# A change to a kernel

A Trainium2 kernel in Tile for eight cores. Each change is traced through the code before it is run; then its result is given, and at the end why.

## The inputs

From the reference program:

~~~python
kernel_name = 'mk_prb_d1_jaxref_r8_4fb7e9'
~~~

The reference program's inputs, by name, type and shape, before any split over the cores:

~~~text
L0_attn_x: bfloat16 [1, 2048, 128]
L0_attn_w_qkv: bfloat16 [3072, 128]
L0_attn_w_fproj: bfloat16 [64, 32]
L0_attn_b_fproj: bfloat16 [64]
L0_attn_w_out: bfloat16 [128, 1024]
L0_attn_b_out: bfloat16 [128]
L0_ffn_w_router: bfloat16 [8, 128]
L0_ffn_w_gate: bfloat16 [256, 128]
L0_ffn_w_down: bfloat16 [8, 128, 256]
~~~

## The kernel

This version passes the check below.

~~~python
import numpy as np
import ml_dtypes
from concourse import mybir
import concourse.bass as bass
from concourse.libnrt import PhysicalAddress
from concourse.replica_groups import get_dma_mask_from_physical, logical_to_physical_core_id
F = mybir.ActivationFunctionType
A = mybir.AluOpType
AX = mybir.AxisListType
BF = mybir.dt.bfloat16
F32 = mybir.dt.float32
N = 2048
D = 128
NT = 16
HD = 64
NE = 8
CAP = 320
EPS = 1e-5
def input_shard_spec():
    return {}
def _tables():
    bf = ml_dtypes.bfloat16
    pos = (np.arange(128)[None, :] * NT + np.arange(NT)[:, None]).reshape(-1).astype(np.float32)
    freqs = (10000.0 ** (-np.arange(0, HD, 2, dtype=np.float32) / HD)).astype(np.float32)
    ang = (pos[None, :] * freqs[:, None]).astype(np.float64)
    cos = np.repeat(np.cos(ang), 2, axis=0)
    sin = np.repeat(np.sin(ang), 2, axis=0)
    cs = np.stack([np.tile(cos, (2, 1)), np.tile(sin, (2, 1))], axis=1)
    ff = np.arange(1, 17, dtype=np.float64)
    fa = pos[None, :].astype(np.float64) * ff[:, None]
    four = np.concatenate([np.sin(fa), np.cos(fa), np.ones((1, N))], axis=0)
    ident = np.eye(128)
    tri = np.triu(np.ones((128, 128)), 1)
    return cs.astype(bf), four.astype(bf), np.concatenate([ident, tri], axis=1).astype(bf)
def _peers(arm):
    first = arm.logical - arm.logical % 8
    phys = [logical_to_physical_core_id(first + r, arm.node_id_4) for r in range(8)]
    return arm.logical % 8, arm.pa.phys, phys
def kernel(tc, ins, outs):
    nc = tc.nc
    x = ins["L0_attn_x"]
    wqkv = ins["L0_attn_w_qkv"]
    wf = ins["L0_attn_w_fproj"]
    bfp = ins["L0_attn_b_fproj"]
    wout = ins["L0_attn_w_out"]
    bout = ins["L0_attn_b_out"]
    wr = ins["L0_ffn_w_router"]
    wg = ins["L0_ffn_w_gate"]
    wd = ins["L0_ffn_w_down"]
    out = outs[0]
    cs_np, four_np, cm_np = _tables()
    cs_d = nc.inline_tensor(cs_np, name="rope_cs")
    four_d = nc.inline_tensor(four_np, name="fourier")
    cm_d = nc.inline_tensor(cm_np, name="cmats")
    PE, ACT = mybir.EngineType.PE, mybir.EngineType.Activation
    DVE, POOL = mybir.EngineType.DVE, mybir.EngineType.Pool
    with (
        tc.sbuf_pool(name="const", bufs=1) as cp,
        tc.sbuf_pool(name="work", bufs=2) as wk,
        tc.psum_pool(name="ps", bufs=2) as ps,
    ):
        nc.scalar.preload_act_table_set("natural_log_exp_and_others")
        log = []
        S = [ps.tile([128, 2, 512], F32, tag=f"s{k}", bufs=1, name=f"s{k}") for k in range(3)]
        O = ps.tile([128, 2, 512], F32, tag="o", bufs=1, name="o")
        turn = [0]
        def slot(dt=F32):
            t = S[turn[0] % 3]
            turn[0] += 1
            return t if dt == F32 else t[:].bitcast(dt)
        xt = cp.tile([128, 9, D], BF, name="xt")
        xb = cp.tile([128, 2, D], BF, name="xb")
        xv = x[0, :, :].rearrange("(p i) d -> p i d", i=NT)
        cm = cp.tile([128, 256], BF, name="cm")
        ident = cm[:, 0:128]
        tri = cm[:, 128:256]
        wqk = cp.tile([128, 3, D], BF, name="wqk")
        cs = cp.tile([128, 2, N], BF, name="cs")
        four = cp.tile([33, N], BF, name="four")
        wfs = cp.tile([64, 32], BF, name="wfs")
        wft = cp.tile([33, 128], BF, name="wft")
        wos = cp.tile([128, 8, D], BF, name="wos")
        wgs = cp.tile([128, 2, D], BF, name="wgs")
        wrs = cp.tile([8, D], BF, name="wrs")
        wds = cp.tile([128, NE, 256], BF, name="wds")
        bo = cp.tile([128, D], BF, name="bo")
        def ldx(c):
            nc.sync.dma_start(out=xt[:, 4 * c : 4 * c + 4, :], in_=xv[:, 4 * c : 4 * c + 4, :])
        def ldcs(c, q=nc.sync):
            q.dma_start(out=cs[:, :, 512 * c : 512 * c + 512], in_=cs_d[:, :, 512 * c : 512 * c + 512])
        ldx(0)
        apid = nc.scalar.partition_id()
        nc.scalar.dma_start(
            out=wqk[:],
            in_=wqkv[:, :].rearrange("(j o) d -> o j d", j=3)[bass.ds(apid * 128, 128), :, :],
        )
        nc.scalar.dma_start(out=xt[:, 8, :], in_=xv[:, bass.ds(apid + 8, 1), :].rearrange("p i d -> p (i d)"))
        ldx(1)
        nc.sync.dma_start(out=cm[:], in_=cm_d[:, :])
        ldcs(0)
        nc.sync.dma_start(out=wfs[:], in_=wf[:, :])
        nc.sync.dma_start(
            out=wft[32:33, :].rearrange("o (r d) -> o r d", r=2),
            in_=bfp[:].unsqueeze(0).unsqueeze(0).to_broadcast([1, 2, 64]),
        )
        nc.sync.dma_start(out=four[:], in_=four_d[:, :])
        ldcs(1)
        ldcs(2)
        ldcs(3)
        nc.sync.dma_start(out=wrs[:], in_=wr[:, :])
        nc.sync.dma_start(out=wgs[:], in_=wg[:, :].rearrange("(a o) d -> o a d", o=128))
        nc.sync.dma_start(out=wds[:], in_=wd[:, :, :].rearrange("e d h -> d e h"))
        spid = nc.sync.partition_id()
        nc.sync.dma_start(out=xb[:], in_=xv[:, bass.ds(spid * 2, 2), :])
        nc.sync.dma_start(out=bo[:], in_=bout[:].unsqueeze(0).to_broadcast([128, D]))
        nc.sync.dma_start(out=wos[:], in_=wout[:, :].rearrange("o (r d) -> o r d", d=128))
        vpid = nc.vector.partition_id()
        epsb = cp.tile([128, 1], F32, name="epsb")
        vaug = cp.tile([128, NT, 2, 65], BF, name="vaug")
        wT = cp.tile([128, 5, 128], BF, name="wT")
        st = cp.tile([128, 9, 6], F32, name="st")
        mv = cp.tile([128, 9, 2], F32, name="mv")
        rstd = cp.tile([128, 9], F32, name="rstd")
        xn = cp.tile([128, 9, D], BF, name="xn")
        xnT = cp.tile([128, N], BF, name="xnT")
        fenc = cp.tile([128, N], BF, name="fenc")
        qT = cp.tile([128, N], BF, name="qT")
        kT = cp.tile([128, N], BF, name="kT")
        recvA = cp.tile([128, 8, 256], BF, name="recvA")
        recvB = cp.tile([128, 8, 512], BF, name="recvB")
        resall = cp.tile([128, 8, 2, D], BF, name="resall")
        res = cp.tile([128, 2, D], BF, name="res")
        base = cp.tile([128, 2, D], F32, name="base")
        woT = cp.tile([128, 8, D], BF, name="woT")
        lgE = cp.tile([128, NT, NE], F32, name="lgE")
        comb = cp.tile([128, NT, NE], F32, name="comb")
        wrT = cp.tile([128, NE], BF, name="wrT")
        wgT = cp.tile([128, 256], BF, name="wgT")
        wdT = cp.tile([128, 2, NE, D], BF, name="wdT")
        nc.vector.memset(epsb[:], EPS)
        nc.gpsimd.memset(vaug[:, :, :, 64:65], 1.0)
        warm = cp.tile([128, 512], BF, name="warm")
        nc.vector.memset(warm[:], 0.0)
        nc.gpsimd.memset(resall[:].rearrange("p r j d -> p (r j d)").bitcast(F32), 0.0)
        nc.gpsimd.memset(recvA[:].rearrange("p r c -> p (r c)").bitcast(F32), 0.0)
        nc.gpsimd.memset(recvB[:].rearrange("p r c -> p (r c)").bitcast(F32), 0.0)
        def stats(c):
            for i in range(4 * c, 4 * c + 4):
                nc.vector.bn_stats(st[:, i, :], xt[:, i, :])
            for i in range(4 * c, 4 * c + 4):
                nc.vector.bn_aggr(mv[:, i, :], st[:, i, :])
        def rs(i0, i1):
            sl = slice(i0, i1)
            lv = wk.tile([128, i1 - i0], F32, name=f"lv{i1 - i0}")
            nc.scalar.activation(lv[:], mv[:, sl, 1], F.Ln, bias=epsb[:])
            nc.scalar.activation(rstd[:, sl], lv[:], F.Exp, scale=-0.5)
        def norm(i, eng):
            eng.tensor_scalar(
                xn[:, i, :], xt[:, i, :], mv[:, i, 0:1], rstd[:, i : i + 1], op0=A.subtract, op1=A.mult
            )
        def xtr_mm(dst, c):
            for j in range(4):
                nc.tensor.transpose(dst[:, 128 * j : 128 * j + 128], xn[:, 4 * c + j, :], ident)
        def fe_mm(dst, c):
            nc.tensor.matmul(dst, wft[:], four[:, 512 * c : 512 * c + 512], start=True, stop=True)
        def proj(ps_ap, j, sl):
            nc.tensor.matmul(ps_ap, wT[:, j, :], xnT[:, sl], start=True, stop=True)
        def rope_u(c, j, dst):
            sl = slice(512 * c, 512 * c + 512)
            pa = slot()
            proj(pa[:, 0, :], j, sl)
            proj(pa[:, 1, :], 3 + j, sl)
            t1 = wk.tile([128, 512], BF, name="t1")
            nc.vector.tensor_tensor(out=t1[:], in0=pa[:, 0, :], in1=cs[:, 0, sl], op=A.mult)
            t2 = wk.tile([128, 512], BF, name="t2")
            nc.vector.tensor_tensor(out=t2[:], in0=pa[:, 1, :], in1=cs[:, 1, sl], op=A.mult)
            t3 = wk.tile([128, 512], BF, name="t3")
            nc.vector.tensor_tensor(out=t3[:], in0=t1[:], in1=fenc[:, sl], op=A.add)
            nc.vector.tensor_tensor(out=dst[:, sl], in0=t3[:], in1=t2[:], op=A.add)
        def v_mm(dst, c):
            for j in range(4):
                i = 4 * c + j
                nc.tensor.matmul(
                    dst[:, 128 * j : 128 * j + 128], xnT[:, 128 * i : 128 * i + 128], wT[:, 2, :], start=True, stop=True
                )
        def v_out(src, c, copy):
            copy(vaug[:, 4 * c : 4 * c + 4, :, 0:64], src.rearrange("p (i h d) -> p i h d", i=4, h=2))
        def vproj(*cs_):
            pv = slot()
            for k, c in enumerate(cs_):
                v_mm(pv[:, k, :], c)
            for k, c in enumerate(cs_):
                v_out(pv[:, k, :], c, nc.vector.tensor_copy)
        BLOCKS = [(0, 4), (4, 4), (8, 4), (12, 2), (14, 1), (15, 1)]
        with (
            tc.collective(
                replica_groups=[list(range(8))], shared_outs=[recvA[:], recvB[:], resall[:], xnT[:, 1024:2048]], sems=6
            ) as cc,
            tc.manual_schedule(engines={PE, ACT, DVE, POOL}),
        ):
            sem_a, sem_r, sem_b, sem_x = cc.sems[0], cc.sems[1], cc.sems[2:5], cc.sems[5]
            def warmup(dst, n):
                for _ in range(n):
                    nc.tensor.matmul(dst, warm[:, 0:128], warm[:], start=True, stop=True)
            def bn(i):
                nc.vector.bn_stats(st[:, i, :], xt[:, i, :])
            def ag(i):
                nc.vector.bn_aggr(mv[:, i, :], st[:, i, :])
            def tt(out, in0, in1, op):
                nc.vector.tensor_tensor(out=out, in0=in0, in1=in1, op=op)
            warmup(O[:, 0, :], 8)
            for i in range(4):
                bn(i)
            for i in range(4):
                ag(i)
            rs(0, 4)
            for i in range(4, 7):
                bn(i)
            tw = slot(BF)[:, 0, :]
            x1 = slot(BF)
            tx, tf = x1[:, 0, :], x1[:, 1, :]
            for j in range(3):
                nc.tensor.transpose(tw[:, 128 * j : 128 * j + 128], wqk[:, j, :], ident)
            nc.tensor.transpose(tf[0:32, 0:64], wfs[:], ident[0:64, 0:64])
            warmup(O[:, 0, :], 1)
            for i in range(4):
                norm(i, nc.vector)
            nc.scalar.copy(wT[:, 0:3, :], tw[:, 0:384].rearrange("p (j d) -> p j d", j=3))
            src = tw[:, 0:256].rearrange("p (g i two) -> p g i two", g=4, two=2)
            dst = wT[:, 3:5, :].rearrange("p j (h two i) -> p (j h) two i", h=2, two=2)
            nc.scalar.mul(dst[:, :, 0, :], src[:, :, :, 1], -1.0)
            nc.scalar.copy(dst[:, :, 1, :], src[:, :, :, 0])
            xtr_mm(tx, 0)
            bn(7)
            bn(8)
            nc.vector.tensor_copy(xnT[:, 0:512], tx[:, 0:512])
            for i in range(4, 9):
                ag(i)
            for r in range(2):
                nc.vector.tensor_copy(wft[0:32, 64 * r : 64 * r + 64], tf[0:32, 0:64])
            rs(4, 9)
            pb = slot()
            pa = slot()
            proj(pa[:, 0, :], 0, slice(0, 512))
            proj(pb[:, 0, :], 3, slice(0, 512))
            proj(pa[:, 1, :], 1, slice(0, 512))
            proj(pb[:, 1, :], 4, slice(0, 512))
            fe_mm(O[:, 0, :], 0)
            v_mm(O[:, 1, :], 0)
            x1 = slot()
            warmup(x1[:, 1, :], 4)
            qb = wk.tile([128, 512], BF, name="qb", bufs=1)
            kb = wk.tile([128, 512], BF, name="kb", bufs=1)
            nc.scalar.copy(qb[:], pb[:, 0, :])
            nc.scalar.copy(kb[:], pb[:, 1, :])
            nc.scalar.copy(fenc[:, 0:512], O[:, 0, :])
            v_out(O[:, 1, :], 0, nc.scalar.copy)
            for i in range(6, 9):
                norm(i, nc.gpsimd)
            c1, c2, c3 = (cp.tile([128, 512], BF, name=f"c{k}") for k in range(3))
            d1, d2, d3 = (cp.tile([128, 512], BF, name=f"d{k}") for k in range(3))
            ka, kz = slice(0, 128), slice(128, 512)
            tt(c1[:], pa[:, 0, :], cs[:, 0, 0:512], A.mult)
            tt(d1[:, ka], pa[:, 1, ka], cs[:, 0, ka], A.mult)
            for i in range(4, 6):
                norm(i, nc.vector)
            tt(c2[:], qb[:], cs[:, 1, 0:512], A.mult)
            tt(d2[:, ka], kb[:, ka], cs[:, 1, ka], A.mult)
            tt(c3[:], c1[:], c2[:], A.add)
            tt(d3[:, ka], d1[:, ka], d2[:, ka], A.add)
            tt(qT[:, 0:512], c3[:], fenc[:, 0:512], A.add)
            tt(kT[:, ka], d3[:, ka], fenc[:, ka], A.add)
            tt(d1[:, kz], pa[:, 1, kz], cs[:, 0, kz], A.mult)
            tx = x1[:].bitcast(BF)[:, 0, :]
            xtr_mm(tx, 1)
            nc.vector.tensor_copy(xnT[:, 512:1024], tx[:, 0:512])
            tt(d2[:, kz], kb[:, kz], cs[:, 1, kz], A.mult)
            tt(d3[:, kz], d1[:, kz], d2[:, kz], A.add)
            tt(kT[:, kz], d3[:, kz], fenc[:, kz], A.add)
            def qk(b, t):
                i0, n = BLOCKS[b]
                k = 4 // n
                s = slot()
                for j in range(k):
                    for h in range(2):
                        kt = k * t + j
                        nc.tensor.matmul(
                            s[:, h, 128 * n * j : 128 * n * (j + 1)],
                            kT[64 * h : 64 * h + 64, 128 * kt : 128 * kt + 128],
                            qT[64 * h : 64 * h + 64, 128 * i0 : 128 * (i0 + n)],
                            start=True,
                            stop=True,
                        )
                p = wk.tile([128, 2, 512], BF, name="p", bufs=14)
                nc.scalar.activation(p[:], s[:], F.Exp, scale=0.125)
                return p
            def av(o, b, p, t):
                i0, n = BLOCKS[b]
                k = 4 // n
                for j in range(k):
                    kt = k * t + j
                    for h in range(2):
                        for u in range(n):
                            c = (j * n + u) * 128
                            nc.tensor.matmul(
                                o[:, h, 65 * u : 65 * u + 65],
                                p[:, h, c : c + 128],
                                vaug[:, kt, h, :],
                                start=(kt == 0 and u == 0),
                                stop=(kt == NT - 1),
                                skip_group_check=True,
                            )
            def finish_dve(b, o):
                i0, n = BLOCKS[b]
                rec = wk.tile([128, 2, n], F32, name=f"rec{n}")
                on = wk.tile([128, n, 2, 64], BF, name=f"on{n}")
                ov = o[:, :, 0 : 65 * n].rearrange("p h (u e) -> p h u e", e=65)
                nc.vector.reciprocal(rec[:], ov[:, :, :, 64])
                nc.vector.tensor_tensor(
                    out=on[:].rearrange("p u h d -> p h u d"),
                    in0=ov[:, :, :, 0:64],
                    in1=rec[:].unsqueeze(3).to_broadcast([128, 2, n, 64]),
                    op=A.mult,
                )
                return on
            def finish_pe(b, on):
                i0, n = BLOCKS[b]
                to = slot(BF)[:, 0, :]
                for u in range(n):
                    nc.tensor.transpose(
                        to[:, 128 * u : 128 * u + 128], on[:, u, :, :].rearrange("p h d -> p (h d)"), ident
                    )
                if b < 3:
                    oT = wk.tile([128, 512], BF, name="oT")
                    dst = oT[:]
                else:
                    c0 = 128 * (i0 - 12)
                    dst = recvB[:, 0, c0 : c0 + 128 * n]
                nc.vector.tensor_copy(dst, to[:, 0 : 128 * n])
                for arm in tc.SwitchCoreId([POOL]):
                    me, here, phys = _peers(arm)
                    if b < 3:
                        for half in range(2):
                            to_r = 2 * b + half
                            if to_r == me:
                                nc.gpsimd.tensor_copy(recvA[:, me, :], oT[:, 256 * half : 256 * half + 256])
                                inc = sum(
                                    get_dma_mask_from_physical(phys[r], here).bit_count() for r in range(8) if r != me
                                )
                                cc.wait_inc(sem_a, inc, acquire=[recvA[:]])
                            else:
                                pa = PhysicalAddress.from_phys(phys[to_r], node_id=arm.node_id_4)
                                cc.remote_dma(
                                    recvA[:, me, :],
                                    oT[:, 256 * half : 256 * half + 256],
                                    remote_sem=sem_a,
                                    pid=pa.pnc,
                                    routing_id=pa.rid,
                                    dma_engine_mask=get_dma_mask_from_physical(here, phys[to_r]),
                                )
                    elif me == 0:
                        inc = sum(get_dma_mask_from_physical(phys[r], here).bit_count() for r in range(1, 8))
                        cc.wait_inc(sem_b[b - 3], inc, acquire=[recvB[:, :, c0 : c0 + 128 * n]])
                    else:
                        pa = PhysicalAddress.from_phys(phys[0], node_id=arm.node_id_4)
                        cc.remote_dma(
                            recvB[:, me, c0 : c0 + 128 * n],
                            dst,
                            remote_sem=sem_b[b - 3],
                            pid=pa.pnc,
                            routing_id=pa.rid,
                            dma_engine_mask=get_dma_mask_from_physical(here, phys[0]),
                        )
            ov_out = out[0, :, :].rearrange("(p i) d -> p i d", i=NT)
            def project_own():
                pp = slot()[:, 0, :]
                for u in range(2):
                    for r in range(8):
                        nc.tensor.matmul(
                            pp[:, 128 * u : 128 * u + 128],
                            recvA[:, r, 128 * u : 128 * u + 128],
                            woT[:, r, :],
                            start=(r == 0),
                            stop=(r == 7),
                        )
                nc.vector.tensor_tensor(
                    out=res[:], in0=pp[:, 0:256].rearrange("p (u d) -> p u d", u=2), in1=base[:], op=A.add
                )
                for arm in tc.SwitchCoreId([POOL]):
                    me, here, phys = _peers(arm)
                    if me == 0:
                        nc.gpsimd.tensor_copy(resall[:, 0, :, :], res[:])
                        inc = sum(get_dma_mask_from_physical(phys[r], here).bit_count() for r in range(1, 8))
                        cc.wait_inc(sem_r, inc, acquire=[resall[:]])
                    else:
                        pa = PhysicalAddress.from_phys(phys[0], node_id=arm.node_id_4)
                        cc.remote_dma(
                            resall[:, me, :, :],
                            res[:],
                            remote_sem=sem_r,
                            pid=pa.pnc,
                            routing_id=pa.rid,
                            dma_engine_mask=get_dma_mask_from_physical(here, phys[0]),
                        )
                nc.sync.dma_start(out=ov_out[:, 0:12, :], in_=resall[:, 0:6, :, :].rearrange("p r j d -> p (r j) d"))
            def project(b):
                i0, n = BLOCKS[b]
                c0 = 128 * (i0 - 12)
                pp = slot()[:, 0, :]
                for u in range(n):
                    for r in range(8):
                        nc.tensor.matmul(
                            pp[:, 128 * u : 128 * u + 128],
                            recvB[:, r, c0 + 128 * u : c0 + 128 * u + 128],
                            woT[:, r, :],
                            start=(r == 0),
                            stop=(r == 7),
                        )
                fo = wk.tile([128, n, D], BF, name=f"fo{n}")
                nc.vector.tensor_tensor(
                    out=fo[:],
                    in0=pp[:, 0 : 128 * n].rearrange("p (u d) -> p u d", u=n),
                    in1=resall[:].rearrange("p r j d -> p (r j) d")[:, i0 : i0 + n, :],
                    op=A.add,
                )
                nc.sync.dma_start(out=ov_out[:, i0 : i0 + n, :], in_=fo[:])
            rt = {}
            def r_weights():
                tr = slot(BF)[:, 0, :]
                nc.tensor.transpose(tr[:, 0:8], wrs[:], ident[0:8, 0:8])
                for a in range(2):
                    nc.tensor.transpose(tr[:, 128 + 128 * a : 256 + 128 * a], wgs[:, a, :], ident)
                nc.vector.tensor_copy(wrT[:], tr[:, 0:8])
                nc.vector.tensor_copy(wgT[:], tr[:, 128:384])
            lg = cp.tile([128, NT, NE], F32, name="lg")
            mx = [cp.tile([128, NT], F32, name=f"m{k}") for k in range(2)]
            sel = cp.tile([128, NT, NE], BF, name="sel")
            eqs = [cp.tile([128, NT, NE], BF, name=f"eq{k}") for k in range(2)]
            rank = cp.tile([128, NE], BF, name="rank")
            for e in range(NE):
                nc.gpsimd.memset(rank[:, e : e + 1], float(NE - e))
            lg2 = cp.tile([128, NT, NE], F32, name="lg2")
            fmx = [cp.tile([128, NT], BF, name=f"fm{k}") for k in range(2)]
            def first_max(k, cur):
                eq, bc = eqs[k], [128, NT, NE]
                tt(eq[:], cur[:], mx[k][:].unsqueeze(2).to_broadcast(bc), A.is_ge)
                tt(eq[:], eq[:], rank[:].unsqueeze(1).to_broadcast(bc), A.mult)
                nc.vector.tensor_reduce(fmx[k][:], eq[:], axis=AX.X, op=A.max)
                tt(eq[:], eq[:], fmx[k][:].unsqueeze(2).to_broadcast(bc), A.is_equal)
            def r_logits():
                pl = slot()[:, 0, :]
                for i in range(NT):
                    nc.tensor.matmul(
                        pl[:, 8 * i : 8 * i + 8], xnT[:, 128 * i : 128 * i + 128], wrT[:], start=True, stop=True
                    )
                nc.vector.tensor_copy(lg[:], pl[:, 0:128].rearrange("p (i e) -> p i e", e=NE))
            def r_first():
                nc.vector.tensor_reduce(mx[0][:], lg[:], axis=AX.X, op=A.max)
                tt(lgE[:], lg[:], mx[0][:].unsqueeze(2).to_broadcast([128, NT, NE]), A.subtract)
                first_max(0, lg)
            def r_second():
                nc.scalar.activation(lgE[:], lgE[:], F.Exp)
                nc.vector.scalar_tensor_tensor(
                    out=lg2[:], in0=eqs[0][:], scalar=-1e30, in1=lg[:], op0=A.mult, op1=A.add
                )
                nc.vector.tensor_reduce(mx[1][:], lg2[:], axis=AX.X, op=A.max)
                first_max(1, lg2)
            def r_sum():
                nc.gpsimd.tensor_tensor(out=sel[:], in0=eqs[0][:], in1=eqs[1][:], op=A.add)
                inc = cp.tile([128, NT, NE], BF, name="inc")
                nc.gpsimd.memset(inc[:, 0, :], 0.0)
                for i in range(1, NT):
                    nc.gpsimd.tensor_tensor(out=inc[:, i, :], in0=inc[:, i - 1, :], in1=sel[:, i - 1, :], op=A.add)
                tot = cp.tile([128, NE], BF, name="tot")
                nc.gpsimd.tensor_tensor(out=tot[:], in0=inc[:, NT - 1, :], in1=sel[:, NT - 1, :], op=A.add)
                rt["v"] = (tot, inc, sel)
            def r_place():
                tot, inc, sel = rt["v"]
                pq = slot()[:, 0, :]
                nc.tensor.matmul(pq[:, 0:8], tri, tot[:], start=True, stop=True)
                room = cp.tile([128, NE], F32, name="room")
                nc.vector.tensor_copy(room[:], pq[:, 0:8])
                posn = cp.tile([128, NT, NE], F32, name="posn")
                nc.vector.tensor_tensor(
                    out=posn[:], in0=inc[:], in1=room[:].unsqueeze(1).to_broadcast([128, NT, NE]), op=A.add
                )
                nc.vector.scalar_tensor_tensor(
                    out=posn[:], in0=posn[:], scalar=float(CAP), in1=sel[:], op0=A.is_lt, op1=A.mult
                )
                gsum = cp.tile([128, NT], F32, name="gsum")
                nc.vector.tensor_reduce(gsum[:], lgE[:], axis=AX.X, op=A.add)
                nc.vector.tensor_tensor(out=comb[:], in0=lgE[:], in1=posn[:], op=A.mult)
                ksum = cp.tile([128, NT], F32, name="ksum")
                nc.vector.tensor_reduce(ksum[:], comb[:], axis=AX.X, op=A.add)
                nc.vector.scalar_tensor_tensor(
                    out=ksum[:], in0=gsum[:], scalar=1e-6, in1=ksum[:], op0=A.mult, op1=A.add
                )
                nc.vector.reciprocal(ksum[:], ksum[:])
                nc.vector.tensor_tensor(
                    out=comb[:], in0=comb[:], in1=ksum[:].unsqueeze(2).to_broadcast([128, NT, NE]), op=A.mult
                )
            def f_wd():
                td = slot(BF)
                for g in range(2):
                    for k in range(8):
                        a, e = k % 2, 4 * g + k // 2
                        nc.tensor.transpose(
                            td[:, g, 128 * k : 128 * k + 128], wds[:, e, 128 * a : 128 * a + 128], ident
                        )
                for g in range(2):
                    nc.vector.tensor_copy(
                        wdT[:, :, 4 * g : 4 * g + 4, :], td[:, g, :].rearrange("p (e a d) -> p a e d", a=2, d=128)
                    )
            hT = cp.tile([128, 2, 256], BF, name="hT")
            co = cp.tile([128, 2, NE], F32, name="co")
            sg = cp.tile([128, 512], F32, name="sg")
            hs = cp.tile([128, 512], F32, name="hs")
            def f_hidden():
                xo = cp.tile([128, 256], BF, name="xo")
                nc.vector.tensor_copy(xo[:], xnT[:, bass.ds(vpid * 256, 256)])
                nc.vector.tensor_tensor(
                    out=base[:],
                    in0=xb[:],
                    in1=bo[:].unsqueeze(1).to_broadcast([128, 2, D]),
                    op=A.add,
                )
                ph = slot()[:, 0, :]
                for a in range(2):
                    nc.tensor.matmul(
                        ph[:, 256 * a : 256 * a + 256], wgT[:, 128 * a : 128 * a + 128], xo[:], start=True, stop=True
                    )
                nc.scalar.activation(sg[:], ph[:], F.Exp, scale=-1.0)
                nc.vector.tensor_copy(hs[:], ph[:])
            def f_silu(k):
                sl = slice(128 * k, 128 * k + 128)
                if k == 0:
                    nc.gpsimd.tensor_scalar(sg[:], sg[:], 1.0, None, op0=A.add)
                nc.vector.reciprocal(sg[:, sl], sg[:, sl])
                nc.gpsimd.tensor_tensor(
                    out=hT[:].rearrange("p a t -> p (a t)")[:, sl], in0=hs[:, sl], in1=sg[:, sl], op=A.mult
                )
            def f_down(j):
                if j == 0:
                    nc.vector.tensor_copy(co[:], comb[:, bass.ds(vpid * 2, 2), :])
                py = slot()
                for g in range(2):
                    for a in range(2):
                        nc.tensor.matmul(
                            py[:, g, :],
                            hT[:, a, 128 * j : 128 * j + 128],
                            wdT[:, a, 4 * g : 4 * g + 4, :].rearrange("p e d -> p (e d)"),
                            start=(a == 0),
                            stop=(a == 1),
                        )
                for e in range(NE):
                    nc.vector.scalar_tensor_tensor(
                        out=base[:, j, :],
                        in0=py[:, e // 4, 128 * (e % 4) : 128 * (e % 4) + 128],
                        scalar=co[:, j, e : e + 1],
                        in1=base[:, j, :],
                        op0=A.mult,
                        op1=A.add,
                    )
            def wo():
                tq = slot(BF)[:, 0, :]
                for r in range(8):
                    nc.tensor.transpose(tq[:, 128 * r : 128 * r + 128], wos[:, r, :], ident)
                nc.vector.tensor_copy(woT[:].rearrange("p r d -> p (r d)"), tq[:])
            def fe_late():
                pf = slot()
                for k in range(2):
                    fe_mm(pf[:, k, :], 2 + k)
                nc.vector.tensor_copy(fenc[:, 1024:2048], pf[:].rearrange("p k c -> p (k c)"))
            mine = cp.tile([128, 128], BF, name="mine")
            def share():
                tm = slot(BF)
                nc.tensor.transpose(tm[:, 0, 0:128], xn[:, 8, :], ident)
                nc.vector.tensor_copy(mine[:], tm[:, 0, 0:128])
                every = xnT[:, 1024:2048].rearrange("p (r f) -> p r f", r=8)
                n = cc.remote_dma_broadcast_einops(every, mine[:], remote_sem=sem_x, repeat="R p f -> S p R f")
                cc.wait_inc(sem_x, n, acquire=[xnT[:, 1024:2048]])
            steps = [(b, t) for h in range(2) for b in range(2) for t in range(8 * h, 8 * h + 8)]
            steps += [(b, t) for b in range(2, len(BLOCKS)) for t in range(4 * BLOCKS[b][1])]
            where = {s: k for k, s in enumerate(steps)}
            av_order = sorted(steps)
            NS = len(steps)
            aux = []
            free = {}
            def at(w, f):
                free.setdefault(w, []).append(f)
            def ax(w, f):
                aux.append((w, f))
            def rope_ax(w, c, j, dst):
                ax(w, lambda: rope_u(c, j, dst))
            ax(2, share)
            ax(3, lambda: vproj(1))
            rope_ax(4, 1, 0, qT)
            ax(7, fe_late)
            rope_ax(9, 2, 1, kT)
            ax(11, lambda: vproj(2, 3))
            rope_ax(13, 3, 1, kT)
            ax(15, r_weights)
            ax(17, r_logits)
            at(18, r_first)
            at(21, r_second)
            at(23, r_sum)
            ax(19, f_wd)
            rope_ax(21, 2, 0, qT)
            ax(28, r_place)
            ax(30, f_hidden)
            for k in range(4):
                at(32 + k, lambda k=k: f_silu(k))
            rope_ax(36, 3, 0, qT)
            ax(38, lambda: f_down(0))
            ax(40, lambda: f_down(1))
            ax(42, wo)
            ax(55, project_own)
            o_of, p_of, fins = {}, {}, []
            state = {"qk": 0, "av": 0, "hold": 0}
            def ready(g):
                if len(log) < 3:
                    return True
                kind, v = log[-3]
                return v <= (g - 1 if kind == "qk" else g - 2)
            def do_qk():
                j = state["qk"]
                log.append(("qk", j))
                p_of[steps[j]] = qk(*steps[j])
                state["qk"] = j + 1
            def do_av(g):
                b, t = s = av_order[state["av"]]
                if t == 0:
                    o_of[b] = O
                av(o_of[b], b, p_of.pop(s), t)
                state["av"] += 1
                if t == 4 * BLOCKS[b][1] - 1:
                    on = finish_dve(b, o_of[b])
                    fins.append((g + 1, lambda b=b, on=on: finish_pe(b, on)))
                    state["hold"] = g + 2
            def av_ok(g):
                if state["av"] >= NS:
                    return False
                s = av_order[state["av"]]
                return where[s] < g and not (s[1] == 0 and g < state["hold"])
            do_qk()
            fe_mm(O[:, 0, :], 1)
            nc.scalar.copy(fenc[:, 512:1024], O[:, 0, :])
            log.append(("aux", 0))
            rope_u(1, 1, kT)
            do_qk()
            for g in range(NS):
                due = [q for q in (fins, aux) if q and q[0][0] <= g]
                if state["qk"] <= g + 1 and g + 1 < NS:
                    do_qk()
                    if not due and state["qk"] < NS and ready(g):
                        do_qk()
                for _ in range(2):
                    if av_ok(g):
                        do_av(g)
                if due and ready(g):
                    f = due[0].pop(0)[1]
                    log.append(("aux", g))
                    f()
                for f in free.get(g, ()):
                    f()
            assert not aux, len(aux)
            while state["av"] < NS:
                do_av(NS)
                while fins:
                    fins.pop(0)[1]()
            project(3)
            project(4)
            project(5)
~~~

## The check

Each version is built for the chip and then run in the instruction-level simulator with its race detector on. The run must end, and the outputs must be finite and agree with the reference within bounds. A version can fail by a data race, a semaphore race, a deadlock, NaN or inf, wrong values, a read of memory that it has not written, or a refusal by the build. The simulator fills memory that was never written with NaN and refuses most reads of bytes that still belong to an earlier tile. Tile gives a tile its slot at its first write; tiles of one tag take their slots in the order in which the code first writes them, while other ready work may be reordered; a deadlock over slots is found when the kernel is built.

## Change 1, to the kernel above

~~~diff
--- before.py
+++ after.py
@@ -60,13 +60,11 @@
         tc.psum_pool(name="ps", bufs=2) as ps,
     ):
         nc.scalar.preload_act_table_set("natural_log_exp_and_others")
-        log = []
         S = [ps.tile([128, 2, 512], F32, tag=f"s{k}", bufs=1, name=f"s{k}") for k in range(3)]
         O = ps.tile([128, 2, 512], F32, tag="o", bufs=1, name="o")
-        turn = [0]
+        pick = [0]
         def slot(dt=F32):
-            t = S[turn[0] % 3]
-            turn[0] += 1
+            t = S[pick[0]]
             return t if dt == F32 else t[:].bitcast(dt)
         xt = cp.tile([128, 9, D], BF, name="xt")
         xb = cp.tile([128, 2, D], BF, name="xb")
@@ -217,6 +215,7 @@
             for i in range(4, 7):
                 bn(i)
             tw = slot(BF)[:, 0, :]
+            pick[0] = 1
             x1 = slot(BF)
             tx, tf = x1[:, 0, :], x1[:, 1, :]
             for j in range(3):
@@ -239,7 +238,9 @@
             for r in range(2):
                 nc.vector.tensor_copy(wft[0:32, 64 * r : 64 * r + 64], tf[0:32, 0:64])
             rs(4, 9)
+            pick[0] = 2
             pb = slot()
+            pick[0] = 0
             pa = slot()
             proj(pa[:, 0, :], 0, slice(0, 512))
             proj(pb[:, 0, :], 3, slice(0, 512))
@@ -247,6 +248,7 @@
             proj(pb[:, 1, :], 4, slice(0, 512))
             fe_mm(O[:, 0, :], 0)
             v_mm(O[:, 1, :], 0)
+            pick[0] = 1
             x1 = slot()
             warmup(x1[:, 1, :], 4)
             qb = wk.tile([128, 512], BF, name="qb", bufs=1)
@@ -499,36 +501,29 @@
                 nc.vector.tensor_tensor(
                     out=comb[:], in0=comb[:], in1=ksum[:].unsqueeze(2).to_broadcast([128, NT, NE]), op=A.mult
                 )
-            def f_wd():
+            def f_wd(g):
                 td = slot(BF)
-                for g in range(2):
-                    for k in range(8):
-                        a, e = k % 2, 4 * g + k // 2
-                        nc.tensor.transpose(
-                            td[:, g, 128 * k : 128 * k + 128], wds[:, e, 128 * a : 128 * a + 128], ident
-                        )
-                for g in range(2):
-                    nc.vector.tensor_copy(
-                        wdT[:, :, 4 * g : 4 * g + 4, :], td[:, g, :].rearrange("p (e a d) -> p a e d", a=2, d=128)
-                    )
+                for k in range(8):
+                    a, e = k % 2, 4 * g + k // 2
+                    nc.tensor.transpose(td[:, 0, 128 * k : 128 * k + 128], wds[:, e, 128 * a : 128 * a + 128], ident)
+                nc.vector.tensor_copy(
+                    wdT[:, :, 4 * g : 4 * g + 4, :], td[:, 0, :].rearrange("p (e a d) -> p a e d", a=2, d=128)
+                )
             hT = cp.tile([128, 2, 256], BF, name="hT")
             co = cp.tile([128, 2, NE], F32, name="co")
             sg = cp.tile([128, 512], F32, name="sg")
             hs = cp.tile([128, 512], F32, name="hs")
+            xo = cp.tile([128, 256], BF, name="xo")
+            hid = []
             def f_hidden():
-                xo = cp.tile([128, 256], BF, name="xo")
-                nc.vector.tensor_copy(xo[:], xnT[:, bass.ds(vpid * 256, 256)])
-                nc.vector.tensor_tensor(
-                    out=base[:],
-                    in0=xb[:],
-                    in1=bo[:].unsqueeze(1).to_broadcast([128, 2, D]),
-                    op=A.add,
-                )
                 ph = slot()[:, 0, :]
                 for a in range(2):
                     nc.tensor.matmul(
                         ph[:, 256 * a : 256 * a + 256], wgT[:, 128 * a : 128 * a + 128], xo[:], start=True, stop=True
                     )
+                hid.append(ph)
+            def f_exp():
+                ph = hid[0]
                 nc.scalar.activation(sg[:], ph[:], F.Exp, scale=-1.0)
                 nc.vector.tensor_copy(hs[:], ph[:])
             def f_silu(k):
@@ -538,6 +533,11 @@
                 nc.vector.reciprocal(sg[:, sl], sg[:, sl])
                 nc.gpsimd.tensor_tensor(
                     out=hT[:].rearrange("p a t -> p (a t)")[:, sl], in0=hs[:, sl], in1=sg[:, sl], op=A.mult
+                )
+            def f_own():
+                nc.vector.tensor_copy(xo[:], xnT[:, bass.ds(vpid * 256, 256)])
+                nc.gpsimd.tensor_tensor(
+                    out=base[:], in0=xb[:], in1=bo[:].unsqueeze(1).to_broadcast([128, 2, D]), op=A.add
                 )
             def f_down(j):
                 if j == 0:
@@ -552,15 +552,16 @@
                             start=(a == 0),
                             stop=(a == 1),
                         )
-                for e in range(NE):
-                    nc.vector.scalar_tensor_tensor(
-                        out=base[:, j, :],
-                        in0=py[:, e // 4, 128 * (e % 4) : 128 * (e % 4) + 128],
-                        scalar=co[:, j, e : e + 1],
-                        in1=base[:, j, :],
-                        op0=A.mult,
-                        op1=A.add,
-                    )
+                ye = cp.tile([128, NE, D], F32, name=f"ye{j}")
+                nc.vector.tensor_tensor(
+                    out=ye[:],
+                    in0=py[:].rearrange("p g (e d) -> p (g e) d", d=D),
+                    in1=co[:, j, :].unsqueeze(2).to_broadcast([128, NE, D]),
+                    op=A.mult,
+                )
+                for n in (4, 2, 1):
+                    nc.gpsimd.tensor_tensor(out=ye[:, 0:n, :], in0=ye[:, 0:n, :], in1=ye[:, n : 2 * n, :], op=A.add)
+                nc.gpsimd.tensor_tensor(out=base[:, j, :], in0=base[:, j, :], in1=ye[:, 0, :], op=A.add)
             def wo():
                 tq = slot(BF)[:, 0, :]
                 for r in range(8):
@@ -588,45 +589,64 @@
             free = {}
             def at(w, f):
                 free.setdefault(w, []).append(f)
-            def ax(w, f):
-                aux.append((w, f))
+            def ax(w, f, hold=2, then=()):
+                aux.append((w, f, hold, then))
             def rope_ax(w, c, j, dst):
-                ax(w, lambda: rope_u(c, j, dst))
-            ax(2, share)
-            ax(3, lambda: vproj(1))
-            rope_ax(4, 1, 0, qT)
-            ax(7, fe_late)
-            rope_ax(9, 2, 1, kT)
-            ax(11, lambda: vproj(2, 3))
-            rope_ax(13, 3, 1, kT)
-            ax(15, r_weights)
-            ax(17, r_logits)
-            at(18, r_first)
-            at(21, r_second)
-            at(23, r_sum)
-            ax(19, f_wd)
-            rope_ax(21, 2, 0, qT)
-            ax(28, r_place)
-            ax(30, f_hidden)
-            for k in range(4):
-                at(32 + k, lambda k=k: f_silu(k))
-            rope_ax(36, 3, 0, qT)
-            ax(38, lambda: f_down(0))
-            ax(40, lambda: f_down(1))
-            ax(42, wo)
+                ax(w, lambda: rope_u(c, j, dst), 3)
+            mine = cp.tile([128, 128], BF, name="mine")
+            def share():
+                tm = slot(BF)
+                nc.tensor.transpose(tm[:, 0, 0:128], xn[:, 8, :], ident)
+                nc.vector.tensor_copy(mine[:], tm[:, 0, 0:128])
+                every = xnT[:, 1024:2048].rearrange("p (r f) -> p r f", r=8)
+                n = cc.remote_dma_broadcast_einops(every, mine[:], remote_sem=sem_x, repeat="R p f -> S p R f")
+                cc.wait_inc(sem_x, n, acquire=[xnT[:, 1024:2048]])
+            steps = [(b, t) for h in range(2) for b in range(2) for t in range(8 * h, 8 * h + 8)]
+            steps += [(b, t) for b in range(2, len(BLOCKS)) for t in range(4 * BLOCKS[b][1])]
+            where = {s: k for k, s in enumerate(steps)}
+            av_order = sorted(steps)
+            NS = len(steps)
+            rope_ax(0, 1, 0, qT)
+            ax(1, share)
+            ax(2, lambda: vproj(1))
+            ax(5, fe_late)
+            rope_ax(8, 2, 1, kT)
+            ax(10, lambda: vproj(2, 3))
+            rope_ax(12, 3, 1, kT)
+            rope_ax(14, 2, 0, qT)
+            rope_ax(16, 3, 0, qT)
+            ax(18, r_weights)
+            ax(20, r_logits, 2, ((1, r_first), (4, r_second), (6, r_sum)))
+            ax(22, lambda: f_wd(0))
+            ax(24, lambda: f_wd(1))
+            ax(26, wo, 2, ((1, f_own),))
+            ax(31, f_hidden, 4, ((1, f_exp), *((3 + k, lambda k=k: f_silu(k)) for k in range(4))))
+            ax(33, r_place)
+            ax(41, lambda: f_down(0), 3)
+            ax(43, lambda: f_down(1), 3)
             ax(55, project_own)
             o_of, p_of, fins = {}, {}, []
             state = {"qk": 0, "av": 0, "hold": 0}
-            def ready(g):
-                if len(log) < 3:
-                    return True
-                kind, v = log[-3]
-                return v <= (g - 1 if kind == "qk" else g - 2)
-            def do_qk():
+            free_at = [0, 1, 0]
+            def claim(g, until):
+                k = min(range(3), key=lambda k: free_at[k])
+                if free_at[k] > g:
+                    return False
+                pick[0] = k
+                free_at[k] = until
+                return True
+            def do_qk(g, force):
                 j = state["qk"]
-                log.append(("qk", j))
+                if not claim(1000 if force else g, j + 1):
+                    return False
                 p_of[steps[j]] = qk(*steps[j])
                 state["qk"] = j + 1
+                return True
+            def filler():
+                for h in range(2):
+                    nc.tensor.matmul(
+                        O[:, h, 260:512], warm[:, 0:128], warm[:, 0:252], start=False, stop=True, skip_group_check=True
+                    )
             def do_av(g):
                 b, t = s = av_order[state["av"]]
                 if t == 0:
@@ -635,39 +655,48 @@
                 state["av"] += 1
                 if t == 4 * BLOCKS[b][1] - 1:
                     on = finish_dve(b, o_of[b])
-                    fins.append((g + 1, lambda b=b, on=on: finish_pe(b, on)))
+                    fins.append((g + 2, lambda b=b, on=on: finish_pe(b, on), 2, ()))
                     state["hold"] = g + 2
             def av_ok(g):
                 if state["av"] >= NS:
                     return False
                 s = av_order[state["av"]]
                 return where[s] < g and not (s[1] == 0 and g < state["hold"])
-            do_qk()
+            pick[0] = 2
+            p_of[steps[0]] = qk(*steps[0])
             fe_mm(O[:, 0, :], 1)
             nc.scalar.copy(fenc[:, 512:1024], O[:, 0, :])
-            log.append(("aux", 0))
+            pick[0] = 0
             rope_u(1, 1, kT)
-            do_qk()
+            pick[0] = 1
+            p_of[steps[1]] = qk(*steps[1])
+            state["qk"] = 2
+            free_at[:] = [2, 2, 1]
             for g in range(NS):
                 due = [q for q in (fins, aux) if q and q[0][0] <= g]
                 if state["qk"] <= g + 1 and g + 1 < NS:
-                    do_qk()
-                    if not due and state["qk"] < NS and ready(g):
-                        do_qk()
-                for _ in range(2):
-                    if av_ok(g):
-                        do_av(g)
-                if due and ready(g):
-                    f = due[0].pop(0)[1]
-                    log.append(("aux", g))
+                    do_qk(g, True)
+                if not due and state["qk"] <= g + 2 and state["qk"] < NS:
+                    do_qk(g, False)
+                n = 0
+                while n < 2 and av_ok(g):
+                    do_av(g)
+                    n += 1
+                if n == 0 and 2 < g < NS - 1:
+                    filler()
+                if due and claim(g, g + due[0][0][2]):
+                    w, f, hold, then = due[0].pop(0); print("AUX",g,w,hold)
                     f()
+                    for dw, f2 in then:
+                        at(g + dw, f2)
                 for f in free.get(g, ()):
                     f()
             assert not aux, len(aux)
             while state["av"] < NS:
                 do_av(NS)
                 while fins:
+                    pick[0] = (pick[0] + 1) % 3
                     fins.pop(0)[1]()
-            project(3)
-            project(4)
-            project(5)
+            for b in range(3, 6):
+                pick[0] = (pick[0] + 1) % 3
+                project(b)
~~~

### Trace

1. The hunks, in diff order.
   - `log` and `turn` go. `slot()` now returns `S[pick[0]]` and advances nothing.
   - Prologue: `pick` is set by hand to 0 (tw), 1 (x1), 2 (pb), 0 (pa), 1 (x1).
   - `f_wd(g)` is split in two and uses bank 0 of a slot.
   - `xo` moves out of `f_hidden`. `f_exp` is split off and reads `hid[0]`. `f_own` writes `xo` and `base`.
   - `f_down` writes new F32 tiles `ye0` and `ye1`, summed on GpSimd.
   - Aux entries become 4-tuples with new times. `mine`, `share` and `steps` are stated a second time.
   - `free_at`, `claim` and `do_qk(g, force)` replace `ready`. `filler()` writes `O[:, h, 260:512]`.
   - `fins` wait g+2. The tail rotates `pick`.

2. Prologue slots. The old turns gave tw=S0, x1=S1, pb=S2, pa=S0, x1=S1, then `qk` step 0 on S2, `rope_u(1,1,kT)` on S0 and `qk` step 1 on S1. The new `pick` values give the same sequence, so nothing moves there.

3. Filler. `warm[:, 0:252]` has 252 columns and 512-260 = 252. The AV groups use at most 65*4 = 260 columns, 0 to 259. Could `start=False` spoil an open sum? The Trainium skill's PSUM page says that a matmul without `first_mm` clears no bits and adds or overwrites only its own columns. The columns are disjoint, and zero is added to finite leftovers of `fe_mm` and `v_mm`, or overwrites them. `finish_dve` reads only columns below 260, and the framework orders two engines on one bank of one tensor. This closes.

4. New operands. In `f_down` the vector multiply has one PSUM input, `py`, and one SBUF input, `co`. The output `ye` is 8*128*4 = 4096 bytes per partition. The GpSimd adds touch only `ye` and `base`, both in SBUF. The folds 0:4 += 4:8, 0:2 += 2:4 and 0:1 += 1:2 cover all eight experts. In `f_wd`, 8*128 = 1024 bf16 columns fill exactly one bank. All legal.

5. The second `mine`. The first tile of that name is never written, and a slot is given at first write, so only the second takes it.

6. The steps. `steps` has 8+8+8+8+16+8+4+4 = 64 entries; 0 to 7 are (0,0) to (0,7). `BLOCKS[0]` is (0,4), so k = 1 and kt = t. `av` reads `vaug[:, kt, h, :]`. Who writes `vaug`? The memset writes only column 64. `v_out(O[:, 1, :], 0, ...)` writes tiles 0 to 3, `vproj(1)` tiles 4 to 7, and `vproj(2, 3)` tiles 8 to 15. Is `vproj(1)` issued before the AV of (0,4)? The loop has to be run, because `claim` can refuse.

7. Start: `free_at` = [2,2,1], `state["qk"]` = 2. The aux order is rope qT (w 0, hold 3), `share` (w 1), `vproj(1)` (w 2).
   - g=0: no qk, since 2 <= 1 is false. `claim(0, 3)`: the minimum is 1 > 0, refused.
   - g=1: forced qk j=2 takes S2 until 3, giving [2,2,3]. AV step 0. `claim(1, ...)`: minimum 2, refused.
   - g=2: j=3 takes S0 until 4, giving [4,2,3]. AV step 1. `claim(2, 5)` takes S1 and the rope runs: [4,5,3].
   - g=3: j=4 takes S2 until 5: [4,5,5]. AV step 2. `share` is due; the minimum is 4 > 3, refused.
   - g=4: j=5 takes S0 until 6: [6,5,5]. AV step 3. The minimum is 5 > 4, refused.
   - g=5: j=6 takes S1 until 7: [6,7,5]. Then `av_ok(5)`: `where[(0,4)]` = 4 < 5 is true, so `do_av` emits the AV of (0,4). Only after it does `claim(5, 7)` take S2 for `share`.

8. `vproj(1)` is still in `aux` at g=5. At g=6, j=7 takes S0 until 8 and [8,7,7] refuses the claim, while the AV of (0,5) is emitted. At g=7, j=8 takes S1 until 9, giving [8,9,7]; the AV of (0,6) is emitted, and then `vproj(1)` claims S2. Three AV steps therefore precede the writer of tiles 4 to 7.

9. Does anything make AV wait for the later writer? `av_ok` tests only `where` and `hold`, not `vaug`. The framework draws dependencies from the access history in program order, so the later copy into `vaug` waits for the earlier read, not the other way round. PE is also under `manual_schedule`, which keeps the written order. Nothing closes this.

10. Would the old pacing have done the same? The log starts qk0, aux0, qk1. At g=2 `log[-3]` is qk1, so `share` runs. At g=3 `log[-3]` is qk3, refused. At g=4 it is aux2, 2 <= 2, so `vproj(1)` runs one trip before the AV at g=5. The passing version met the deadline; the new rope entry in front misses it.

11. The bytes read: `vaug[:, 4, h, 0:64]` has no earlier writer under any name, and the "const" pool has bufs=1. Those bytes hold the fill value, NaN, and the matmul at kt=4 reads them.

12. Remaining places, briefly. qT chunk 1 is written at g=2, before step 8 reads it. Live `p` tiles peak at 29-16 = 13 at g=26, under 14, so no slot deadlock. `finish_pe(2)` becomes due near g=50, before `project_own` at 55. Whether a forced qk can take `ph` before `f_exp` matters only far after g=5.

13. Weighing: the unwritten read at g=5 is fixed by program order on every schedule and core. It is the first fault met. Its visible form may be NaN in the sums, but the cause and first event is a matmul operand never written. The forecast is a failure by a read of unwritten memory, with NaN as the neighbouring label.

Verdict before the run: it reads memory that it has not written, or goes out of bounds (chance of passing: 3 in 100).

### Result

The version read memory that it had not written, or went out of bounds.

~~~text
concourse.bass_interp.WorkerFailure: Worker process crashed during simulation: 1 (exit code 1), 2 (exit code 1), 3 (exit code 1), 4 (exit code 1), 5 (exit code 1), 6 (exit code 1), 7 (exit code 1), 8 (exit code 1)
Worker 1 raised RuntimeError: Attempt to read data for sbuf tensor vaug_146 (id: 20) accessed memory that's partially uninitialized
(The other workers' errors are in this exception's `raised`, and on stderr.)
~~~

## Trying a fix

Steps 7, 8 and 11 already found this fault. The message's partially uninitialized `vaug_146` is the `vaug` whose tiles 4 to 7 `vproj(1)` fills at g=7, two trips after the AV at g=5. A repair must put `vproj(1)` into the first granted claim, g=2, keeping the rope before step 8's qk.

~~~diff
--- before.py
+++ after.py
@@ -607,7 +607,7 @@
             av_order = sorted(steps)
             NS = len(steps)
-            rope_ax(0, 1, 0, qT)
-            ax(1, share)
-            ax(2, lambda: vproj(1))
+            ax(0, lambda: vproj(1))
+            rope_ax(1, 1, 0, qT)
+            ax(2, share)
             ax(5, fe_late)
             rope_ax(8, 2, 1, kT)
~~~

`vproj(1)` claims S1 at g=2, the rope at g=4, `share` at g=7, so (0,4) at g=5 and qk 8 at g=7 find their data. Counting on: `fe_late` g=9, kT ropes 11 and 16, `vproj(2, 3)` 14, qT ropes 19 and 22, all before their readers. The tail is the risk: `f_down(0)` at g=45 precedes `f_silu(3)` but reads only slices 0 and 2; `project_own` lands at 55. An untried later fault remains possible. Chance of passing: 85 in 100.

The patched version passed the check.

The run confirms that with `vproj(1)` first in the queue every step finds its data; the patched version was not run on a chip. The patch cures the fault by emission order alone: the qT rope moves from g=2 to g=4 and `share` from g=5 to g=7. The first granted claim was not the only place for `vproj(1)`, as the try's "must" says: by the same count (not run), `share`, `vproj(1)` and the rope in that order would claim at g=2, 4 and 6, still before the AV at g=5 and qk 8 at g=7. `av_ok` still tests nothing about `vaug`, nor `do_qk` about `qT` and `kT`, so a later retiming could repeat the slip there.

## Why change 1 failed

The rule comes from the code and the message: a read is ordered only behind writers already emitted, and the simulator refuses most reads of unwritten bytes, this matmul operand's among them. `av_ok` tests only `where` and `hold`, so before the change only the order of the queue and its pacing protected the `av` lines: `vproj(1)` stood second, behind `share`, and ran at g=4. Change 1 puts the qT rope in front of both, and `vproj(1)` runs at g=7. The new pacing alone is not to blame: counted with the old `log` rule, the new order would run `vproj(1)` at g=6, also after the AV of (0,4).

A chip (not run) would be harmed: the code gives that AV no V values, so it would multiply leftover SBUF bytes into O.

The trace in hindsight. The forecast was right. Steps 7 and 8 decided it, with step 9 showing that `av_ok` had no test for V. Step 10 also recounts. The 64 steps of step 6 and the g=50 in step 12 hold too.

One number is false, without effect on the verdict. Step 12 counts 29-16 = 13 live `p` tiles at g=26, but the entry in `fins` from g=24 is due at g=26, so `not due` bars the extra `do_qk`. Only 28 QK steps have been emitted by then, which makes the peak 28-16 = 12, still under 14.

The result settles step 13's doubt between an unwritten read and NaN: the read itself was refused. Step 12's question about `ph` before `f_exp` closes by a recount of the patched version: `f_hidden` takes S2 at g=39 until 43, and the forced qk at g=40 takes S0, so `f_exp` reads `ph` first. The passing run showed no second fault.

To carry over. When a change replaces the pacing rule of a hand-scheduled loop or puts a job in front of its queue, run the slot claims trip by trip and check that each producer is emitted before the first consumer, whose own gate may test nothing about it.
